# A change to a kernel

A Trainium2 kernel in Tile. Each change is traced through the code before it is run; then its result is given, and at the end why.

## The inputs

The reference program's inputs, by name, type and shape:

~~~text
x: float32 [16, 256, 256]
ctx_1024: float32 [16, 256, 256]
mask_BxS2_bk1: bool [16, 256]
L0_attn_A: float32 [64, 64]
L0_attn_Bm: float32 [256, 64]
L0_attn_W_imp: float32 [256, 64]
L0_attn_W_router: float32 [64, 256]
L0_attn_compress: float32 [64, 256, 128]
L0_attn_K: float32 [8192, 128]
L0_attn_V: float32 [8192, 256]
L0_xattn_Wq: float32 [256, 1024]
L0_xattn_Wkv: float32 [256, 2048]
L0_xattn_Wo: float32 [1024, 256]
L0_xattn_bo: float32 [256]
L0_ffn_controller: float32 [256, 32, 4]
L0_ffn_f1: float32 [256, 32, 4, 32]
L0_ffn_bias: float32 [32, 4, 32]
L0_ffn_f2: float32 [32, 4, 32, 256]
~~~

## The kernel

This version passes the check below. Parts that the changes do not touch are left out, as marked.

~~~python
from contextlib import ExitStack
from functools import partial
import concourse.bass as bass
import concourse.tile as tile
from concourse import mybir
from concourse._compat import with_exitstack
F32 = mybir.dt.float32
FR = mybir.dt.float32r
BF = mybir.dt.bfloat16
U32 = mybir.dt.uint32
U8 = mybir.dt.uint8
AF = mybir.ActivationFunctionType
ALU = mybir.AluOpType
AX = mybir.AxisListType
PSUM = bass.MemoryType.PSUM
DRAM = bass.MemoryType.DRAM
B, S, D, T = 16, 256, 256, 4096
NT = T // 128
R, NC, NK, SD = 128, 64, 8192, 64
H, DH = 16, 64
E5 = 148.4131591025766
EM5 = 0.006737946999085467
@with_exitstack
def decoder(ctx, tc, x, xT, cT, mT, A, AT, BmT, WiT, WrT, comp, KT, V, Wq, Wkv, Wo, bo,
            ctl, f1, fb, f2, ident, tie, bd4, out):
    nc = tc.nc
    vec, act, pool, pe, sp = nc.vector, nc.scalar, nc.gpsimd, nc.tensor, nc.sync
    def mm3(ps, lh, ll, rh, rl, start, stop):
        pe.matmul(ps, lh, rh, start=start, stop=False)
        pe.matmul(ps, lh, rl, start=False, stop=False)
        pe.matmul(ps, ll, rh, start=False, stop=stop)
    cst = ctx.enter_context(tc.tile_pool(name="cst", bufs=1))
    dr = ctx.enter_context(tc.tile_pool(name="dr", bufs=1, space=DRAM))
    idt = cst.tile([128, 128], F32, name="idt")
    sp.dma_start(idt, ident)
    mhalf = cst.tile([128, 1], F32, name="mhalf")
    pool.memset(mhalf, -0.5)
    scd = dr.tile([2, B, 128, 128], F32, name="scd")
    wks = dr.tile([128, 2, 2, 2048], F32, name="wks")
    x1d = [dr.tile([256, D], F32, name=f"x1d{b}") for b in range(B)]
    x1td = [dr.tile([128, 2, S], F32, name=f"x1td{b}") for b in range(B)]
    khd = [dr.tile([2, 64, H, S], F32, name=f"khd{p}") for p in range(B // 2)]
    kld = [dr.tile([2, 128, 8, S], F32, name=f"kld{p}") for p in range(B // 2)]
    vsd = [dr.tile([512, 1024], F32, name=f"vsd{p}") for p in range(B // 2)]
    zd = [dr.tile([2, 4, 256], F32, name=f"zd{m}") for m in range(2 * B)]
    rd = [dr.tile([2048], F32, name=f"rd{m}") for m in range(2 * B)]
    x2d = [dr.tile([256, D], F32, name=f"x2d{b}") for b in range(B)]
    pmd = [dr.tile([128, 256], F32, name=f"pmd{b}") for b in range(B)]
    itd = dr.tile([128, 128, D], F32, name="itd")
    def ln_stats(y, sm):
        st = sm.tile([128, 6], F32, name="ln_st", tag="ln_st")
        vec.bn_stats(st, y)
        mv = sm.tile([128, 2], F32, name="ln_mv", tag="ln_mv")
        vec.bn_aggr(mv, st)
        rs = sm.tile([128, 1], F32, name="ln_rs", tag="ln_rs")
        pool.tensor_scalar(rs, mv[:, 1:2], 1e-5, None, ALU.add)
        pool.tensor_tensor(rs, rs, mhalf, ALU.pow)
        return mv, rs
    def ln_apply(dst, y, st):
        vec.tensor_scalar(dst, y, st[0][:, 0:1], st[1], ALU.subtract, ALU.mult)
    def layernorm(dst, y, sm):
        ln_apply(dst, y, ln_stats(y, sm))
    def split(hdst, ldst, f):
        act.copy(hdst, f)
        pool.tensor_tensor(ldst, f, hdst, ALU.subtract)
    def routing(KTh, KTl, wqh, wql):
        with ExitStack() as es:
            ent = lambda **k: es.enter_context(tc.tile_pool(**k))
# ... lines 69 to 75 left out
            bank = lambda p, tag: p.tile([128, 512], F32, name=tag, tag=tag)
            Tk = p1.tile([128, 2, 2, 64], F32, name="sq")
# ... lines 78 to 80 left out
            bmt = p1.tile([64, 256], F32, name="bmt")
            sp.dma_start(bmt, BmT)
            wr = p1.tile([128, 2, 64], F32, name="wr")
            sp.dma_start(wr, WrT.rearrange("(c p) n -> p c n", p=128))
            xf = p1.tile([128, 2, T], F32, name="xf")
            for g in range(8):
                sp.dma_start(xf[:, :, g * 512:(g + 1) * 512], xT[:, g * 512:(g + 1) * 512].rearrange("(c p) t -> p c t", p=128))
            wit = p1.tile([64, 256], F32, name="wit")
            sp.dma_start(wit, WiT)
            hpm = p1.tile([128, 2, 16, 32], F32, name="hpm")
            pool.memset(hpm, 0.0)
            w2 = p1.tile([128, 32], F32, name="w2")
            pool.memset(w2, 0.0)
            def load_comp(c, cf=None):
                if cf is None:
                    cf = cp.tile([128, 2048], F32, name="cf")
                sp.dma_start(cf, comp[:, c * 2048:(c + 1) * 2048])
                cfs.append(cf)
            cfs = []
            for c in range(16):
                kf = kp.tile([128, 512], F32, name="kf", bufs=4)
# ... lines 102 to 106 left out
            for c in range(4):
                kf = kp.tile([128, 512], F32, name="kf", bufs=4)
# ... lines 109 to 111 left out
            for c in range(8):
                kf = kp.tile([128, 512], F32, name="kf", bufs=4)
                t = kp.tile([128, 2, 512], FR, name="wt", bufs=2)
# ... lines 115 to 119 left out
            for k in range(7):
# ... lines 121 to 124 left out
                t1 = p1.tile([128, 2, 2, 64], F32, name=f"sq{k}")
                vec.tensor_copy(t1, ps[:, 0:256].rearrange("p (x a e) -> p x a e", x=2, a=2))
                sq.append(t1)
            def powers(k0, nm):
                st = p1.tile([128, 16, 64], F32, name=f"st{nm}")
                vec.tensor_copy(st[0:64, 0, :], idt[0:64, 0:64])
                vec.tensor_copy(st[64:128, 0, :], idt[64:128, 64:128])
                for k in range(4):
                    m = 1 << k
                    ps = bank(ps_c, "chain")
                    pe.matmul(ps[:, 0:m * 64], sq[k0 + k][0:64, 1].rearrange("p a e -> p (a e)"),
                              st[0:64, 0:m, :].rearrange("p k e -> p (k e)"), start=True, stop=True)
                    vec.tensor_copy(st[:, m:2 * m, :].rearrange("p k e -> p (k e)"), ps[:, 0:m * 64])
                return st
            pB = powers(4, "b")
            W2 = p1.tile([128, 2, 16, 64], F32, name="W2")
# ... lines 141 to 152 left out
            vS = p1.tile([128, 16, 16], F32, name="vS")
# ... lines 154 to 163 left out
            er = p1.tile([128, NT, 64], F32, name="er")
            mx = p1.tile([128, NT], F32, name="mx")
            for g in range(NT // 8):
# ... lines 167 to 172 left out
                rs = p1.tile([128, 512], F32, name="rs", bufs=2)
# ... lines 174 to 189 left out
            hT = p1.tile([64, 16], F32, name="hT")
# ... lines 191 to 206 left out
            nm = p1.tile([128, 1], F32, name="nm")
            vec.tensor_reduce(nm, ips[:, 0:256], AX.X, ALU.max)
            vec.tensor_scalar(nm, nm, -1.0, None, ALU.mult)
            il = p1.tile([128, 256], F32, name="il")
            ss = p1.tile([128, 1], F32, name="ss")
# ... lines 212 to 221 left out
            for i in range(4):
                for hf in range(2):
                    for j in range(4):
                        b = j * 4 + i
                        pe.matmul(nps[j * 32:(j + 1) * 32, 0:64], hpm[:, hf, b, :], er[:, b * 2 + hf, :],
                                  start=(i == 0 and hf == 0), stop=(i == 3 and hf == 1), tile_position=(0, j * 32))
            load_comp(7, er.rearrange("p t n -> p (t n)"))
            nw = p1.tile([128, 2, 64], F32, name="nw")
            rn = p1.tile([128, 1], F32, name="rn")
            vec.tensor_reduce(rn, nps[:, 0:64], AX.X, ALU.add)
            vec.tensor_scalar(rn, rn, 1e-8, None, ALU.add)
            vec.reciprocal(rn, rn)
            vec.tensor_scalar(nw, nps[:, 0:64].unsqueeze(1).broadcast_to([128, 2, 64]), rn, None, ALU.mult)
            wps = bank(ps_a, "hps")
            pe.transpose(wps[:, 0:128], nw.rearrange("p a n -> p (a n)"), idt)
            for g in range(2):
                r = slice(g * 64, g * 64 + 64)
                vec.tensor_copy(w2[r, g * 16:g * 16 + 16].rearrange("n (j i) -> n j i", i=4),
                                wps[r, 0:128].rearrange("n (j q) -> n j q", j=4)[:, :, 0:4])
            scv = scd.rearrange("c b p r -> (c b) (p r)").rearrange("m (g q n) -> m g q n", q=4, n=512)
            for c in range(8):
                so = xf[:, 0, c * 512:(c + 1) * 512]
                ps = bank(ps_s, "scp")
                for q in range(4):
                    pe.matmul(ps[q * 32:(q + 1) * 32, :], w2, cfs[c][:, q * 512:(q + 1) * 512], start=True, stop=True,
                              tile_position=(0, q * 32))
                if c % 2:
                    act.copy(so, ps)
                else:
                    vec.tensor_copy(so, ps)
                if c % 4 == 3:
                    for q in range(4):
                        sp.dma_start(scv[:, c - 3:c + 1, q, :],
                                     xf[q * 32:(q + 1) * 32, 0, (c - 3) * 512:(c + 1) * 512].rearrange("m (g n) -> m g n", n=512))
    def layer_a(wqh, wql):
        with ExitStack() as es:
            ent = lambda **k: es.enter_context(tc.tile_pool(**k))
            kp = ent(name="a_k", bufs=1, side="right")
            KTh = kp.tile([128, NK], FR, name="KTh")
            KTl = kp.tile([128, NK], FR, name="KTl")
# ... lines 262 to 266 left out
            sm = ent(name="a_sm", bufs=6)
            psS = ent(name="psS", bufs=2, space=PSUM)
            psP = ent(name="psP", bufs=2, space=PSUM)
            psQ = ent(name="psQ", bufs=1, space=PSUM)
            psT = ent(name="psT", bufs=1, space=PSUM)
            def evac_split(ps):
                f = tp.tile([128, 512], F32, name="sf", bufs=4)
                t = tp.tile([128, 2, 512], FR, name="st", bufs=2)
                act.copy(f, ps)
                split(t[:, 0, :], t[:, 1, :], f)
                return t.bitcast(F32)
            cts = [None]
            vw_ = {}
            def load_pair(p):
                cth = tp.tile([128, 2, 512], FR, name="cth")
                ctl_ = tp.tile([128, 2, 512], FR, name="ctl")
                for dc in range(2):
                    f = tp.tile([128, 512], F32, name="sf", bufs=4)
                    sp.dma_start(f, cT[dc * 128:(dc + 1) * 128, p * 512:(p + 1) * 512])
                    split(cth[:, dc, :], ctl_[:, dc, :], f)
                cts[0] = cth, ctl_
            def k_unit(p, c):
                cth, ctl_ = cts[0]
                w = wp.tile([128, 2, 2, 128], FR, name="kw")
                sp.dma_start(w.bitcast(F32), wks[:, :, :, c * 128:(c + 1) * 128])
                ps = psP.tile([128, 512], F32, name="pj")
                for dc in range(2):
                    mm3(ps, w[:, 0, dc, :], w[:, 1, dc, :], cth[:, dc, :], ctl_[:, dc, :], dc == 0, dc == 1)
                t = evac_split(ps).rearrange("q l (b s) -> q l b s", b=2)
                for hp in range(2):
                    sp.dma_start(khd[p][:, :, 2 * c + hp, :].rearrange("b d s -> d b s"), t[hp * 64:(hp + 1) * 64, 0])
                sp.dma_start(kld[p][:, :, c, :].rearrange("b q s -> q b s"), t[:, 1])
            def v_unit(p, c, tt):
                cth, ctl_ = cts[0]
                if tt == 0:
                    vw_[c] = wp.tile([128, 2, 2, 256], FR, name="vw")
                    sp.dma_start(vw_[c].bitcast(F32), wks[:, :, :, 1024 + c * 256:1280 + c * 256])
                w = vw_[c]
                ps = psP.tile([128, 512], F32, name="pj")
                for k in range(2):
                    tk = slice(tt * 256 + k * 128, tt * 256 + k * 128 + 128)
                    for dc in range(2):
                        mm3(ps[:, k * 256:(k + 1) * 256], cth[:, dc, tk], ctl_[:, dc, tk],
                            w[:, 0, dc, :], w[:, 1, dc, :], dc == 0, dc == 1)
                f = tp.tile([128, 512], F32, name="sf", bufs=4)
                act.copy(f, ps)
                sp.dma_start(vsd[p][tt * 256:(tt + 1) * 256, c * 256:(c + 1) * 256].rearrange("(k q) n -> q k n", q=128),
                             f.rearrange("q (k n) -> q k n", k=2))
            def make_q(b):
                xb = tp.tile([128, 2, 256], F32, name="xb")
                sp.dma_start(xb, xT[:, b * 256:(b + 1) * 256].rearrange("(c p) s -> p c s", p=128))
                sc = tp.tile([128, 2, 128], F32, name="sc")
                sp.dma_start(sc, scd[:, b].rearrange("c p r -> p c r"))
                ps = psQ.tile([128, 512], F32, name="pq")
                for dc in range(2):
                    pe.matmul(ps[:, 0:256], sc[:, dc, :], xb[:, dc, :], start=(dc == 0), stop=(dc == 1))
                qh = tp.tile([128, 256], FR, name="qh", bufs=2)
                ql = tp.tile([128, 256], FR, name="ql", bufs=2)
                qf = tp.tile([128, 256], F32, name="qf")
                act.copy(qf, ps[:, 0:256])
                split(qh, ql, qf)
                qs[b] = qh, ql
            sqr = 1.0 / (float(R) ** 0.5)
            qs, s_, g_, y_ = {}, {}, {}, {}
            def score_chunk(n, c):
                qh, ql = qs[n // 2]
                tk = slice((n % 2) * 128, (n % 2) * 128 + 128)
                if c == 0:
                    s_[n] = ssp[n % 2].tile([128, NK], F32, name="s")
                ps = psS.tile([128, 1024], F32, name="ss")
                for k in range(2):
                    o = slice(c * 1024 + k * 512, c * 1024 + k * 512 + 512)
                    mm3(ps[:, k * 512:(k + 1) * 512], qh[:, tk], ql[:, tk], KTh[:, o], KTl[:, o], True, True)
                act.copy(s_[n][:, c * 1024:(c + 1) * 1024], ps)
            def topk_max(n):
                s = s_[n]
                m8 = sm.tile([128, 8], F32, name="m8")
                vec.max(m8, s)
                w = sm.tile([128, 8], F32, name="w")
                nm = sm.tile([128, 1], F32, name="nm")
                vec.tensor_scalar(nm, m8[:, 0:1], -sqr, None, ALU.mult)
                sw = sm.tile([128, 1], F32, name="sw")
                act.activation(w, m8, AF.Exp, bias=nm, scale=sqr, accum_out=sw)
                g_[n] = m8, w, sw
            def topk_index(n):
                m8, w, sw = g_[n]
                i8 = sm.tile([128, 8], U32, name="i8")
                vec.max_index(i8, m8, s_.pop(n))
                vec.reciprocal(sw, sw)
                vec.tensor_scalar(w, w, sw, None, ALU.mult)
                gs = []
                for k in range(8):
                    g = gp.tile([128, D], F32, name="g")
                    pool.indirect_dma_start(out=g, out_offset=None, in_=V,
                                            in_offset=bass.IndirectOffsetOnAxis(ap=i8[:, k:k + 1], axis=0))
                    gs.append(g)
                g_[n] = gs, w
            def load_x(n):
                y_[n] = tp.tile([128, D], F32, name="y", bufs=3)
                sp.dma_start(y_[n], x[n * 128:n * 128 + 128, :])
            def combine(n):
                gs, w = g_.pop(n)
                y = y_[n]
                if n == N - 1:
                    for k in range(8):
                        vec.scalar_tensor_tensor(y, gs[k], w[:, k:k + 1], y, ALU.mult, ALU.add)
                else:
                    for k in range(8):
                        act.activation(gs[k], gs[k], AF.Copy, scale=w[:, k:k + 1])
                        if k:
                            pool.tensor_tensor(gs[0], gs[0], gs[k], ALU.add)
                    vec.tensor_tensor(y, y, gs[0], ALU.add)
                y_[n] = y, ln_stats(y, sm)
            def finish(n):
                b, tt = n // 2, n % 2
                tk = slice(tt * 128, tt * 128 + 128)
                y, st = y_.pop(n)
                ln_apply(y, y, st)
                sp.dma_start(x1d[b][tk, :], y)
                ps = psT.tile([128, 512], F32, name="pt")
                for dc in range(2):
                    pe.transpose(ps[:, dc * 128:(dc + 1) * 128], y[:, dc * 128:(dc + 1) * 128], idt)
                f = tp.tile([128, 2, 128], F32, name="x1f", bufs=2)
                act.copy(f, ps[:, 0:256].rearrange("p (c t) -> p c t", c=2))
                sp.dma_start(x1td[b][:, :, tk], f)
            make_q(0)
            make_q(1)
            for c in range(8):
                score_chunk(0, c)
            N = 2 * B
            for n in range(N + 2):
# ... lines 398 to 422 left out
                if 0 <= n - 1 < N:
                    combine(n - 1)
                if n % 2 == 1 and (n + 1) // 2 + 1 < B:
                    make_q((n + 1) // 2 + 1)
    def layer_b(wqh, wql):
        with ExitStack() as es:
            ent = lambda **k: es.enter_context(tc.tile_pool(**k))
            lp = ent(name="b_l", bufs=4, side="right")
            ep = ent(name="b_e", bufs=4, side="right")
            e1 = ent(name="b_e1", bufs=2)
            cb = ent(name="b_c", bufs=1)
# ... lines 434 to 436 left out
            sm = ent(name="b_sm", bufs=2)
            psE = ent(name="psE", bufs=4, space=PSUM)
            psA = ent(name="psA", bufs=2, space=PSUM)
            psQ = ent(name="psQ", bufs=1, space=PSUM)
            psO = ent(name="psO", bufs=1, space=PSUM)
            mu = cb.tile([128, 2, 16], U8, name="mu")
            sp.dma_start(mu, mT.rearrange("(c p) b -> p c b", p=128))
            ub = cb.tile([128, 2, 16], F32, name="ub")
            vec.tensor_copy(ub, mu)
            vec.tensor_scalar(ub, ub, E5 - EM5, EM5, ALU.mult, ALU.add)
            vts = []
            for k in range(2):
                vts.append(cb.tile([128, 2, 512], F32, name=f"v{k}"))
            on = cb.tile([128, 32], F32, name="on")
            pool.memset(on, 1.0)
            qk, uz_, o_, x1_, z_, x1T, es_ = {}, {}, {}, {}, {}, {}, {}
            def load_batch(b):
                xh = e1.tile([128, 2, 256], FR, name="x1Th")
                xl = e1.tile([128, 2, 256], FR, name="x1Tl")
                xf = e1.tile([128, 2, 256], F32, name="x1Tf", bufs=1)
                sp.dma_start(xf, x1td[b])
                split(xh, xl, xf)
                x1T[b] = xh, xl
            def load_x1(b):
                x1 = e1.tile([128, 2, D], F32, name="x1", bufs=3)
                sp.dma_start(x1, x1d[b].rearrange("(c p) d -> p c d", p=128))
                pool.tensor_tensor(x1, x1, bob.unsqueeze(1).broadcast_to([128, 2, D]), ALU.add)
                x1_[b] = x1
            def load_quarter(i):
                b, g = i // 4, i % 4
                p, k = b // 2, b % 2
                if g == 0:
                    load_batch(b)
                hs = slice(g * 4, g * 4 + 4)
                k1 = lp.tile([128, 4, 256], FR, name="k1")
                k2 = lp.tile([128, 2, 256], FR, name="k2")
                for hf in range(2):
                    sp.dma_start(k1.bitcast(F32)[hf * 64:(hf + 1) * 64], khd[p][k, :, hs, :])
                sp.dma_start(k2.bitcast(F32), kld[p][k, :, g * 2:g * 2 + 2, :])
                q1 = lp.tile([128, 4, 256], FR, name="q1")
                xh, xl = x1T[b]
                ps = psQ.tile([128, 512], F32, name="pq")
                for c in range(2):
                    w = slice((2 * g + c) * 128, (2 * g + c) * 128 + 128)
                    for dc in range(2):
                        mm3(ps[:, c * 256:(c + 1) * 256], wqh[:, dc, w], wql[:, dc, w], xh[:, dc, :], xl[:, dc, :], dc == 0, dc == 1)
                pv = ps.rearrange("p (c s) -> p c s", c=2)
                for hp in range(2):
                    r, o = slice(hp * 64, hp * 64 + 64), slice(64 - hp * 64, 128 - hp * 64)
                    act.copy(q1[r, hp::2, :], pv[r])
                    vec.tensor_tensor(q1[o, hp::2, :], pv[r], q1[r, hp::2, :], ALU.subtract)
                qk[i] = q1, k1, k2
            def load_v(m):
                b, g = m // 2, m % 2
                p, o = b // 2, (b % 2) * 256
                sp.dma_start(vts[m % 2], vsd[p][o:o + 256, g * 512:(g + 1) * 512].rearrange("(c j) n -> j c n", j=128))
            def scores(m, pr):
                b = m // 2
                q1, k1, k2 = qk[2 * m + pr // 2]
                pq = pr % 2
                e = ep.tile([128, 1024], F32, name="e")
                pss = [psE.tile([128, 2, 256], F32, name=f"sps{a}", bufs=2) for a in range(2)]
                for jc in range(2):
                    j = slice(jc * 128, jc * 128 + 128)
                    for hp in range(2):
                        pe.matmul(pss[hp][:, jc, :], k1[:, pq * 2 + hp, j], q1[:, pq * 2 + hp, :], start=True, stop=False)
                    for hp in range(2):
                        hs = slice(hp * 64, hp * 64 + 64)
                        pe.matmul(pss[hp][:, jc, :], k2[hs, pq, j], q1[hs, pq * 2 + hp, :], start=False, stop=True)
                for hp in range(2):
                    act.activation(e.rearrange("p (c a s) -> p a c s", c=2, a=2)[:, hp], pss[hp], AF.Exp, scale=DH ** -0.5)
                for jc in range(2):
                    w = e[:, jc * 512:(jc + 1) * 512]
                    vec.tensor_scalar(w, w, ub[:, jc, b:b + 1], EM5, ALU.min, ALU.max)
                es = ep.tile([128, 512], F32, name="es")
                pool.tensor_tensor(es, e[:, 0:512], e[:, 512:1024], ALU.add)
                return e, es
            def weigh(m, pr, e, es):
                v = vts[m % 2]
                if pr == 0:
                    uz_[m] = up.tile([128, 4, 512], F32, name="uz")
                av = psA.tile([128, 512], F32, name="av")
                for jc in range(2):
                    for hp in range(2):
                        h = pr * 2 + hp
                        pe.matmul(av[hp * 64:(hp + 1) * 64, 0:256], v[:, jc, h * 64:(h + 1) * 64],
                                  e[:, jc * 512 + hp * 256:jc * 512 + hp * 256 + 256], start=(jc == 0), stop=(jc == 1))
                if pr % 2 == 0:
                    es_[m] = es
                    act.copy(uz_[m][:, pr, 0:256], av[:, 0:256])
                else:
                    for q in range(4):
                        pe.matmul(av[q * 32:(q + 1) * 32, 256:512], on, (es_[m], es)[q // 2][:, (q % 2) * 256:(q % 2) * 256 + 256],
                                  start=True, stop=True, tile_position=(0, q * 32))
                    act.copy(uz_[m][:, pr, :], av)
                if pr == 3:
                    for q in range(4):
                        sp.dma_start(zd[m][:, q:q + 1].rearrange("c q n -> q c n"), uz_[m][q * 32:q * 32 + 1, 1::2, 256:512])
            def z_load(m):
                z_[m] = sm.tile([128, 16], F32, name="z")
                sp.dma_start(z_[m], zd[m].rearrange("c q n -> (c q n)").rearrange("(p n) -> p n", p=128))
            def z_inv(m):
                z = z_.pop(m)
                vec.reciprocal(z, z)
                sp.dma_start(rd[m].rearrange("(p n) -> p n", p=128), z)
            def r_load(m):
                z_[m] = op.tile([128, 4, 256], F32, name="rz", bufs=1)
                for hp in range(2):
                    sp.dma_start(z_[m][hp * 64:(hp + 1) * 64],
                                 rd[m].rearrange("(a c h n) -> h a c n", a=1, h=2, n=256)[hp].broadcast_to([64, 4, 256]))
            def norm(m):
                oh = op.tile([128, 4, 256], FR, name="oh", bufs=3)
                ol = op.tile([128, 4, 256], FR, name="ol", bufs=3)
                of = op.tile([128, 4, 256], F32, name="of", bufs=1)
                vec.tensor_tensor(of, uz_.pop(m)[:, :, 0:256], z_.pop(m), ALU.mult)
                split(oh, ol, of)
                o_[m] = oh, ol
            tl_ = {}
            def tail(b, qt):
                x1 = x1_[b]
                halves = [o_[2 * b], o_[2 * b + 1]]
                if qt == 0:
                    tl_[b] = [op.tile([128, 2, 256], FR, name="x2Th", bufs=1), op.tile([128, 2, 256], FR, name="x2Tl", bufs=1)], []
                ts_ = slice(qt * 128, qt * 128 + 128)
                ps = psO.tile([128, 512], F32, name="po")
                for c in range(8):
                    oh, ol = halves[c // 4]
                    mm3(ps[:, 0:256], oh[:, c % 4, ts_], ol[:, c % 4, ts_], woh[:, c, :], wol[:, c, :], c == 0, c == 7)
                y = op.tile([128, D], F32, name="y")
                vec.tensor_tensor(y, ps[:, 0:256], x1[:, qt, :], ALU.add)
                layernorm(y, y, sm)
                tl_[b][1].append(y)
            def tail_t(b, qt):
                x2T, ys = tl_[b]
                y = ys[qt]
                ts_ = slice(qt * 128, qt * 128 + 128)
                sp.dma_start(x2d[b][ts_, :], y)
                pt = psO.tile([128, 512], F32, name="po")
                for dc in range(2):
                    pe.transpose(pt[:, dc * 128:(dc + 1) * 128], y[:, dc * 128:(dc + 1) * 128], idt)
                ptv = pt[:, 0:256].rearrange("p (c t) -> p c t", c=2)
                act.copy(x2T[0][:, :, ts_], ptv)
                vec.tensor_tensor(x2T[1][:, :, ts_], ptv, x2T[0][:, :, ts_], ALU.subtract)
            def tail_r(b):
                x2T, _ = tl_.pop(b)
                ps = psO.tile([128, 512], F32, name="po")
                for dc in range(2):
                    mm3(ps[:, 0:256], cth[:, dc, :], ctl_[:, dc, :], x2T[0][:, dc, :], x2T[1][:, dc, :], dc == 0, dc == 1)
                lg = op.tile([128, 8, 32], F32, name="lg", bufs=1)
                vec.tensor_tensor(lg, ps[:, 0:256].rearrange("p (g t) -> p g t", t=32),
                                  tieb.unsqueeze(1).broadcast_to([128, 8, 32]), ALU.add)
                gm = sm.tile([128, 8], F32, name="gm")
                vec.tensor_reduce(gm, lg, AX.X, ALU.max)
                vec.tensor_tensor(lg, lg, gm.unsqueeze(2).broadcast_to([128, 8, 32]), ALU.is_equal)
                sp.dma_start(pmd[b], lg.rearrange("p g t -> p (g t)"))
            M = 2 * B
            pend = []
# ... lines 594 to 604 left out
            for i in range(4 * M + 14):
                m, pr = i // 4, i % 4
                if i == 3:
                    cth = cw.tile([128, 2, 128], FR, name="cth")
                    ctl_ = cw.tile([128, 2, 128], FR, name="ctl")
                    f = e1.tile([128, 1024], F32, name="e")
                    fv = f[:, 0:256].rearrange("p (c n) -> p c n", c=2)
                    sp.dma_start(fv, ctl.rearrange("(c p) n -> p c n", p=128))
                    act.copy(cth, fv)
                    vec.tensor_tensor(ctl_, fv, cth, ALU.subtract)
                    bob = cw.tile([128, D], F32, name="bob")
                    sp.dma_start(bob, bo.rearrange("(a d) -> a d", a=1).broadcast_to([128, D]))
                    tieb = cw.tile([128, 32], F32, name="tieb")
                    sp.dma_start(tieb, tie.rearrange("(a d) -> a d", a=1).broadcast_to([128, 32]))
                    woh = cw.tile([128, 8, 256], FR, name="woh")
                    wol = cw.tile([128, 8, 256], FR, name="wol")
                    for c in range(2):
                        f = e1.tile([128, 1024], F32, name="e")
                        fv = f.rearrange("p (c n) -> p c n", c=4)
                        sp.dma_start(fv, Wo[c * 512:(c + 1) * 512, :].rearrange("(c p) n -> p c n", p=128))
                        act.copy(woh[:, 4 * c:4 * c + 4, :], fv)
                        vec.tensor_tensor(wol[:, 4 * c:4 * c + 4, :], fv, woh[:, 4 * c:4 * c + 4, :], ALU.subtract)
                if i % 8 == 7 and i // 8 < B:
                    load_x1(i // 8)
# ... lines 629 to 632 left out
                if m < M:
                    pend.append((m, pr) + scores(m, pr))
                if len(pend) > 2 or (m >= M and pend):
                    weigh(*pend.pop(0))
                for j in jobs.pop(i, []):
                    j()
    def layer_f():
        with ExitStack() as es:
            ent = lambda **k: es.enter_context(tc.tile_pool(**k))
            cf = ent(name="f_c", bufs=1)
            dp = ent(name="f_d", bufs=2)
            wk = ent(name="f_w", bufs=2)
            sm = ent(name="f_sm", bufs=3)
            psD = ent(name="psD", bufs=2, space=PSUM)
            psI = ent(name="psI", bufs=2, space=PSUM)
            psN = ent(name="psN", bufs=2, space=PSUM)
            psT = ent(name="psT", bufs=2, space=PSUM)
            m4 = cf.tile([128, 4], F32, name="m4")
            sp.dma_start(m4, bd4)
            fbt = cf.tile([128, 32], F32, name="fbt")
            sp.dma_start(fbt, fb)
            pn = cf.tile([128, NT, 128], BF, name="pn")
            for b in range(B):
                pm = wk.tile([128, 256], F32, name="pm")
                sp.dma_start(pm, pmd[b])
                for tt in range(2):
                    ps = psT.tile([128, 512], F32, name="pt")
                    pe.transpose(ps[:, 0:128], pm[:, tt * 128:(tt + 1) * 128], idt)
                    act.copy(pn[:, b * 2 + tt, :], ps[:, 0:128])
            for hf in range(2):
                dsp = dp.tile([128, 2, 64, 128], F32, name="dsp")
                for t in range(NT):
                    xf = wk.tile([128, D], F32, name="xf", bufs=3)
                    sp.dma_start(xf, x2d[t // 2][(t % 2) * 128:(t % 2) * 128 + 128])
                    xs = wk.tile([128, 2, D], FR, name="xs", bufs=3)
                    act.copy(xs[:, 0], xf)
                    pool.tensor_tensor(xs[:, 1], xf, xs[:, 0], ALU.subtract)
                    bdt = wk.tile([128, 4, 64], FR, name="bdt")
                    vec.tensor_tensor(bdt, pn[:, t, hf * 64:hf * 64 + 64].unsqueeze(1).broadcast_to([128, 4, 64]),
                                      m4.unsqueeze(2).broadcast_to([128, 4, 64]), ALU.mult)
                    ps = psD.tile([128, 2, 256], F32, name="pd")
                    for dc in range(2):
                        for hl in range(2):
                            pe.matmul(ps[:, dc, :], xs[:, hl, dc * 128:(dc + 1) * 128], bdt.rearrange("p g e -> p (g e)"),
                                      start=(hl == 0), stop=(hl == 1))
                    src = ps.rearrange("p c (g e) -> p c e g", g=4)
                    if t % 2 == 0:
                        act.copy(dsp[:, :, :, t * 4:t * 4 + 4], src)
                    else:
                        vec.tensor_copy(dsp[:, :, :, t * 4:t * 4 + 4], src)
                for k in range(16):
                    kb = hf * 16 + k
                    f1t = wk.tile([128, 2, 128], F32, name="f1t", bufs=3)
                    sp.dma_start(f1t, f1[:, kb * 128:(kb + 1) * 128].rearrange("(c p) n -> p c n", p=128))
                    f2f = wk.tile([128, D], F32, name="f2f", bufs=3)
                    sp.dma_start(f2f, f2[kb * 128:(kb + 1) * 128, :])
                    f2h = wk.tile([128, D], FR, name="f2h")
                    f2l = wk.tile([128, D], FR, name="f2l")
                    act.copy(f2h, f2f)
                    pool.tensor_tensor(f2l, f2f, f2h, ALU.subtract)
                    ps = psI.tile([128, 128], F32, name="pi")
                    for e in range(4):
                        for dc in range(2):
                            pe.matmul(ps[e * 32:(e + 1) * 32, :], f1t[:, dc, e * 32:(e + 1) * 32],
                                      dsp[:, dc, k * 4 + e, :], start=(dc == 0), stop=(dc == 1),
                                      tile_position=(0, e * 32))
                    inn = wk.tile([128, 128], F32, name="inn")
                    act.activation(inn, ps, AF.Relu, bias=fbt[:, kb:kb + 1])
                    ih = wk.tile([128, 128], F32, name="ih")
                    vec.tensor_copy(ih.bitcast(FR), inn)
                    il = wk.tile([128, 128], F32, name="il")
                    pool.tensor_tensor(il, inn, ih, ALU.subtract)
                    bh = wk.tile([128, 4, 128], FR, name="bh")
                    bl = wk.tile([128, 4, 128], FR, name="bl")
                    for eng, dst, src in ((vec, bh, ih), (pool, bl, il)):
                        eng.tensor_tensor(dst, src.unsqueeze(1).broadcast_to([128, 4, 128]),
                                          m4.unsqueeze(2).broadcast_to([128, 4, 128]), ALU.mult)
                    it = wk.tile([128, 4, D], F32, name="it")
                    for e2 in range(2):
                        pq = psN.tile([128, 2, 256], F32, name="pn")
                        for e in range(2):
                            mm3(pq[:, e, :], bh[:, e2 * 2 + e, :], bl[:, e2 * 2 + e, :], f2h, f2l, True, True)
                        if e2 == 0:
                            act.copy(it[:, 0:2, :], pq)
                        else:
                            vec.tensor_copy(it[:, 2:4, :], pq)
                    sp.dma_start(itd[:, kb * 4:kb * 4 + 4, :], it)
            for t in range(NT):
                pm = wk.tile([128, 128], F32, name="pm2", bufs=3)
                sp.dma_start(pm, pmd[t // 2][:, (t % 2) * 128:(t % 2) * 128 + 128])
                ii = wk.tile([128, 4, D], F32, name="ii", bufs=3)
                sp.dma_start(ii, itd[t * 4:(t + 1) * 4].rearrange("g e d -> e g d"))
                x2 = wk.tile([128, D], F32, name="x2", bufs=3)
                sp.dma_start(x2, x2d[t // 2][(t % 2) * 128:(t % 2) * 128 + 128, :])
                ps = psT.tile([128, 512], F32, name="pt")
                for g in range(4):
                    pe.matmul(ps[g * 32:(g + 1) * 32, 0:256], pm[:, g * 32:(g + 1) * 32], ii[:, g, :], start=True, stop=True,
                              tile_position=(0, g * 32))
                y = wk.tile([128, D], F32, name="y", bufs=3)
                vec.tensor_tensor(y, ps[:, 0:256], x2, ALU.add)
                layernorm(y, y, sm)
                sp.dma_start(out[t * 128:(t + 1) * 128, :], y)
    with tc.tile_pool(name="wq", bufs=1, side="right") as qp:
        wqh = qp.tile([128, 2, 1024], FR, name="wqh")
        wql = qp.tile([128, 2, 1024], FR, name="wql")
        layer_a(wqh, wql)
        layer_b(wqh, wql)
    layer_f()
def kernel(x, ctx_1024, mask_BxS2_bk1, L0_attn_A, L0_attn_Bm, L0_attn_W_imp, L0_attn_W_router, L0_attn_compress,
           L0_attn_K, L0_attn_V, L0_xattn_Wq, L0_xattn_Wkv, L0_xattn_Wo, L0_xattn_bo, L0_ffn_controller,
           L0_ffn_f1, L0_ffn_bias, L0_ffn_f2):
    import numpy as np
    import concourse.bacc as bacc
    from concourse.bass_utils import run_bass_kernel_spmd
    a = lambda v: np.asarray(v)
    x2 = a(x).reshape(T, D)
    host = {
        "x": x2,
        "xT": x2.T,
        "cT": a(ctx_1024).reshape(T, D).T,
        "mT": a(mask_BxS2_bk1).T,
# ... lines 754 to 765 left out
        "ctl": a(L0_ffn_controller).reshape(D, 128),
        "f1": a(L0_ffn_f1).reshape(D, 4096),
        "fb": a(L0_ffn_bias).reshape(32, 128).T,
        "f2": a(L0_ffn_f2).reshape(4096, D),
        "ident": np.eye(128, dtype=np.float32),
        "tie": np.linspace(0.0, 1e-06, 32, dtype=np.float32),
# ... lines 772 to 775 left out
    for name, v in host.items():
        v = np.ascontiguousarray(v)
        arrays[f"in_{name}_dram"] = v
        args.append(nc.dram_tensor(f"in_{name}_dram", v.shape, mybir.dt.from_np(v.dtype), kind="ExternalInput").ap())
    args.append(nc.dram_tensor("out_0_dram", (T, D), F32, kind="ExternalOutput").ap())
    with tile.TileContext(nc, schedule_with_timeline_sim=True) as tc:
        decoder(tc, *args)
    r = run_bass_kernel_spmd(nc, [arrays], core_ids=[0])
    return r.results[0]["out_0_dram"].reshape(B, S, D)
~~~

## The check

Each version is built for the chip and then run in the instruction-level simulator with its race detector on. The run must end, and the outputs must be finite and agree with the reference within bounds. A version can fail by a data race, a semaphore race, a deadlock, NaN or inf, wrong values, a read of memory that it has not written, or a refusal by the build. The simulator fills memory that was never written with NaN and refuses most reads of bytes that still belong to an earlier tile. Tile gives a tile its slot at its first write; tiles of one tag take their slots in the order in which the code first writes them, while other ready work may be reordered; a deadlock over slots is found when the kernel is built.

## Change 1, to the kernel above

~~~diff
--- before.py
+++ after.py
@@ -639,99 +639,111 @@
     def layer_f():
         with ExitStack() as es:
             ent = lambda **k: es.enter_context(tc.tile_pool(**k))
-            cf = ent(name="f_c", bufs=1)
-            dp = ent(name="f_d", bufs=2)
-            wk = ent(name="f_w", bufs=2)
+            pp = ent(name="f_p", bufs=12, side="right")
+            dp = ent(name="f_d", bufs=2, side="right")
+            wk = ent(name="f_w", bufs=3)
             sm = ent(name="f_sm", bufs=3)
+            dd = ent(name="f_dd", bufs=1)
             psD = ent(name="psD", bufs=2, space=PSUM)
+            psT = ent(name="psT", bufs=2, space=PSUM)
+            psN = ent(name="psN", bufs=2, space=PSUM)
             psI = ent(name="psI", bufs=2, space=PSUM)
-            psN = ent(name="psN", bufs=2, space=PSUM)
-            psT = ent(name="psT", bufs=2, space=PSUM)
-            m4 = cf.tile([128, 4], F32, name="m4")
+            m4 = wk.tile([128, 4], F32, name="m4", bufs=1)
             sp.dma_start(m4, bd4)
-            fbt = cf.tile([128, 32], F32, name="fbt")
+            fbt = wk.tile([128, 32], F32, name="fbt", bufs=1)
             sp.dma_start(fbt, fb)
-            pn = cf.tile([128, NT, 128], BF, name="pn")
-            for b in range(B):
-                pm = wk.tile([128, 256], F32, name="pm")
-                sp.dma_start(pm, pmd[b])
-                for tt in range(2):
-                    ps = psT.tile([128, 512], F32, name="pt")
-                    pe.transpose(ps[:, 0:128], pm[:, tt * 128:(tt + 1) * 128], idt)
-                    act.copy(pn[:, b * 2 + tt, :], ps[:, 0:128])
-            for hf in range(2):
-                dsp = dp.tile([128, 2, 64, 128], F32, name="dsp")
-                for t in range(NT):
-                    xf = wk.tile([128, D], F32, name="xf", bufs=3)
-                    sp.dma_start(xf, x2d[t // 2][(t % 2) * 128:(t % 2) * 128 + 128])
-                    xs = wk.tile([128, 2, D], FR, name="xs", bufs=3)
-                    act.copy(xs[:, 0], xf)
-                    pool.tensor_tensor(xs[:, 1], xf, xs[:, 0], ALU.subtract)
-                    bdt = wk.tile([128, 4, 64], FR, name="bdt")
-                    vec.tensor_tensor(bdt, pn[:, t, hf * 64:hf * 64 + 64].unsqueeze(1).broadcast_to([128, 4, 64]),
-                                      m4.unsqueeze(2).broadcast_to([128, 4, 64]), ALU.mult)
-                    ps = psD.tile([128, 2, 256], F32, name="pd")
+            pm_, x2_, dsp_, dd_ = {}, {}, {}, {}
+            def disp(h, eh, i):
+                t = h * 16 + i
+                b, tk = t // 2, slice((t % 2) * 128, (t % 2) * 128 + 128)
+                if i == 0:
+                    dsp_[h, eh] = dp.tile([128, 2, 64, 64], F32, name="dsp")
+                dsp = dsp_[h, eh]
+                if eh == 0:
+                    if t % 2 == 0:
+                        pm_[b] = pp.tile([128, 256], F32, name="pm")
+                        sp.dma_start(pm_[b], pmd[b])
+                    x2_[t] = wk.tile([128, D], F32, name="x2", bufs=24)
+                    sp.dma_start(x2_[t], x2d[b][tk])
+                xs = wk.tile([128, 2, D], FR, name="xs")
+                act.copy(xs[:, 0], x2_[t])
+                pool.tensor_tensor(xs[:, 1], x2_[t], xs[:, 0], ALU.subtract)
+                er = slice(eh * 64, eh * 64 + 64)
+                pt = psT.tile([128, 512], F32, name="pt")
+                pe.transpose(pt[:, 0:64], pm_[b][er, tk], idt[er, er])
+                bdt = pp.tile([128, 4, 64], FR, name="bdt", bufs=3)
+                vec.tensor_tensor(bdt, pt[:, 0:64].unsqueeze(1).broadcast_to([128, 4, 64]),
+                                  m4.unsqueeze(2).broadcast_to([128, 4, 64]), ALU.mult)
+                ps = psD.tile([128, 2, 256], F32, name="pd")
+                for dc in range(2):
+                    for hl in range(2):
+                        pe.matmul(ps[:, dc, :], xs[:, hl, dc * 128:(dc + 1) * 128], bdt.rearrange("p g e -> p (g e)"),
+                                  start=(hl == 0), stop=(hl == 1))
+                src = ps.rearrange("p c (g e) -> p c e g", g=4)
+                if i % 2 == 0:
+                    act.copy(dsp[:, :, :, i * 4:i * 4 + 4], src)
+                else:
+                    vec.tensor_copy(dsp[:, :, :, i * 4:i * 4 + 4], src)
+            def ffn(h, eh, k):
+                kb = eh * 16 + k
+                dsp = dsp_[h, eh]
+                if kb == 0:
+                    dd_[h] = dd.tile([128, 64, D], F32, name="dd")
+                f1t = wk.tile([128, 2, 128], F32, name="f1t", bufs=4)
+                sp.dma_start(f1t, f1[:, kb * 128:(kb + 1) * 128].rearrange("(c p) n -> p c n", p=128))
+                f2t = wk.tile([128, D], F32, name="f2t", bufs=4)
+                sp.dma_start(f2t, f2[kb * 128:(kb + 1) * 128, :])
+                ps = psI.tile([128, 512], F32, name="pi")
+                for e in range(4):
                     for dc in range(2):
-                        for hl in range(2):
-                            pe.matmul(ps[:, dc, :], xs[:, hl, dc * 128:(dc + 1) * 128], bdt.rearrange("p g e -> p (g e)"),
-                                      start=(hl == 0), stop=(hl == 1))
-                    src = ps.rearrange("p c (g e) -> p c e g", g=4)
-                    if t % 2 == 0:
-                        act.copy(dsp[:, :, :, t * 4:t * 4 + 4], src)
-                    else:
-                        vec.tensor_copy(dsp[:, :, :, t * 4:t * 4 + 4], src)
-                for k in range(16):
-                    kb = hf * 16 + k
-                    f1t = wk.tile([128, 2, 128], F32, name="f1t", bufs=3)
-                    sp.dma_start(f1t, f1[:, kb * 128:(kb + 1) * 128].rearrange("(c p) n -> p c n", p=128))
-                    f2f = wk.tile([128, D], F32, name="f2f", bufs=3)
-                    sp.dma_start(f2f, f2[kb * 128:(kb + 1) * 128, :])
-                    f2h = wk.tile([128, D], FR, name="f2h")
-                    f2l = wk.tile([128, D], FR, name="f2l")
-                    act.copy(f2h, f2f)
-                    pool.tensor_tensor(f2l, f2f, f2h, ALU.subtract)
-                    ps = psI.tile([128, 128], F32, name="pi")
-                    for e in range(4):
-                        for dc in range(2):
-                            pe.matmul(ps[e * 32:(e + 1) * 32, :], f1t[:, dc, e * 32:(e + 1) * 32],
-                                      dsp[:, dc, k * 4 + e, :], start=(dc == 0), stop=(dc == 1),
-                                      tile_position=(0, e * 32))
-                    inn = wk.tile([128, 128], F32, name="inn")
-                    act.activation(inn, ps, AF.Relu, bias=fbt[:, kb:kb + 1])
-                    ih = wk.tile([128, 128], F32, name="ih")
-                    vec.tensor_copy(ih.bitcast(FR), inn)
-                    il = wk.tile([128, 128], F32, name="il")
-                    pool.tensor_tensor(il, inn, ih, ALU.subtract)
-                    bh = wk.tile([128, 4, 128], FR, name="bh")
-                    bl = wk.tile([128, 4, 128], FR, name="bl")
-                    for eng, dst, src in ((vec, bh, ih), (pool, bl, il)):
-                        eng.tensor_tensor(dst, src.unsqueeze(1).broadcast_to([128, 4, 128]),
-                                          m4.unsqueeze(2).broadcast_to([128, 4, 128]), ALU.mult)
-                    it = wk.tile([128, 4, D], F32, name="it")
-                    for e2 in range(2):
-                        pq = psN.tile([128, 2, 256], F32, name="pn")
-                        for e in range(2):
-                            mm3(pq[:, e, :], bh[:, e2 * 2 + e, :], bl[:, e2 * 2 + e, :], f2h, f2l, True, True)
-                        if e2 == 0:
-                            act.copy(it[:, 0:2, :], pq)
-                        else:
-                            vec.tensor_copy(it[:, 2:4, :], pq)
-                    sp.dma_start(itd[:, kb * 4:kb * 4 + 4, :], it)
-            for t in range(NT):
-                pm = wk.tile([128, 128], F32, name="pm2", bufs=3)
-                sp.dma_start(pm, pmd[t // 2][:, (t % 2) * 128:(t % 2) * 128 + 128])
-                ii = wk.tile([128, 4, D], F32, name="ii", bufs=3)
-                sp.dma_start(ii, itd[t * 4:(t + 1) * 4].rearrange("g e d -> e g d"))
-                x2 = wk.tile([128, D], F32, name="x2", bufs=3)
-                sp.dma_start(x2, x2d[t // 2][(t % 2) * 128:(t % 2) * 128 + 128, :])
+                        pe.matmul(ps[e * 32:(e + 1) * 32, 0:64], f1t[:, dc, e * 32:(e + 1) * 32],
+                                  dsp[:, dc, k * 4 + e, :], start=(dc == 0), stop=(dc == 1), tile_position=(0, e * 32))
+                inn = wk.tile([128, 64], F32, name="inn")
+                act.activation(inn, ps[:, 0:64], AF.Relu, bias=fbt[:, kb:kb + 1])
+                bd = wk.tile([128, 4, 64], F32, name="bd")
+                (vec if k % 2 else pool).tensor_tensor(bd, inn.unsqueeze(1).broadcast_to([128, 4, 64]),
+                                                       m4.unsqueeze(2).broadcast_to([128, 4, 64]), ALU.mult)
+                pq = psN.tile([128, 2, D], F32, name="pq")
+                for e2 in range(2):
+                    pe.matmul(pq[:, e2, :], bd[:, e2 * 2:e2 * 2 + 2, :].rearrange("p e g -> p (e g)"), f2t, start=True, stop=True)
+                it = wk.tile([128, 2, D], F32, name="it", bufs=4)
+                if k % 2:
+                    act.copy(it, pq)
+                else:
+                    vec.tensor_copy(it, pq)
+                for e2 in range(2):
+                    sp.dma_start(dd_[h][kb * 4 + e2 * 2:kb * 4 + e2 * 2 + 2], it[:, e2, :])
+            def combine(h, i):
+                t = h * 16 + i
+                b, o = t // 2, (t % 2) * 128
                 ps = psT.tile([128, 512], F32, name="pt")
                 for g in range(4):
-                    pe.matmul(ps[g * 32:(g + 1) * 32, 0:256], pm[:, g * 32:(g + 1) * 32], ii[:, g, :], start=True, stop=True,
-                              tile_position=(0, g * 32))
-                y = wk.tile([128, D], F32, name="y", bufs=3)
-                vec.tensor_tensor(y, ps[:, 0:256], x2, ALU.add)
+                    pe.matmul(ps[g * 32:(g + 1) * 32, 0:256], pm_[b][:, o + g * 32:o + g * 32 + 32], dd_[h][:, i * 4 + g, :],
+                              start=True, stop=True, tile_position=(0, g * 32))
+                y = wk.tile([128, D], F32, name="y")
+                vec.tensor_tensor(y, ps[:, 0:256], x2_[t], ALU.add)
                 layernorm(y, y, sm)
                 sp.dma_start(out[t * 128:(t + 1) * 128, :], y)
+            for eh in range(2):
+                for i in range(16):
+                    disp(0, eh, i)
+            for k in range(16):
+                ffn(0, 0, k)
+            for k in range(16):
+                ffn(0, 1, k)
+                if k % 2:
+                    disp(1, 0, k // 2)
+            for k in range(16):
+                combine(0, k)
+                if k % 2:
+                    disp(1, 0, 8 + k // 2)
+            for k in range(16):
+                ffn(1, 0, k)
+                disp(1, 1, k)
+            for k in range(16):
+                ffn(1, 1, k)
+            for k in range(16):
+                combine(1, k)
     with tc.tile_pool(name="wq", bufs=1, side="right") as qp:
         wqh = qp.tile([128, 2, 1024], FR, name="wqh")
         wql = qp.tile([128, 2, 1024], FR, name="wql")
~~~

### Trace

**Step 1. Hunks in order.**
- Pools: `f_c` goes. `pp` (12) and `dp` (2) are on the right, `wk` (3), `sm` and `dd` (1) on the left. PSUM pools `psD`, `psT`, `psN`, `psI` keep two buffers each.
- `m4` and `fbt` move into `wk` with `bufs=1`. `pn` and its preload loop are removed.
- `disp(h, eh, i)`: keeps `pm` and `x2` resident, transposes half of `pm` into `pt`, builds `bdt`, fills a `[128, 2, 64, 64]` `dsp`.
- `ffn(h, eh, k)`: tokens come in halves of 64 groups. It uses plain F32 matmuls, a block-diagonal `bd`, and SBUF-to-SBUF DMAs into `dd` in place of `itd`.
- `combine(h, i)`: reads `pm_`, `dd_`, `x2_`, then layernorm and `out`.
- Driver loops: interleave `disp(1, ...)` with `ffn` and `combine` of half 0.

**Step 2. SBUF space.** In bytes per partition, `pp` is 12 × 1024 + 3 × 1024 = 15360. `dp` is 2 × 32768 = 65536. `wk` is 32 + 128 + 24576 (`x2`) + 6144 (`xs`) + 4096 + 4096 + 768 (`inn`) + 3072 (`bd`) + 8192 (`it`) + 3072 (`y`) = 54176. `sm` is 288, `dd` is 65536, `cst` is 544. The total is 201440. The old layer came to 131072 + 8352 + 62976 + 288 + 544 = 203232, so the new one is smaller, and it is about 11,400 below about 212,800. Space is sufficient.

**Step 3. PSUM.** `pd`, `pt`, `pq` and `pi` are each 2 KiB per partition, one bank, twice: 8 banks. `pt` has one shape, `[128, 512]`, in both `disp` and `combine`, so the shared tag is sound.

**Step 4. The half transpose.** `pe.transpose(pt[:, 0:64], pm_[b][er, tk], idt[er, er])`. For eh = 1 the input is partitions 64 to 127 by 128 tokens, and the identity is the diagonal block at 64:128, which is itself an identity. Both operands start at partition 64; the output is 128 tokens by 64 experts. Is a K = 64 operand at partition 64 with 128 outputs legal without `tile_position`? `scores` issues `k2[hs, pq, j]` against `q1[hs, ...]` with exactly that geometry into 128 partitions. A different row tile writing the same bank would be a hazard if concurrent, but successive transposes alternate over two `pt` slots, and a slot returns only after `bdt` has read it. Input and output are both F32, so the write rule for PSUM holds.

**Step 5. `bdt` and dispatch.** `vec.tensor_tensor(bdt, pt[...], m4...)` has one PSUM and one SBUF tensor input, which the Trainium skill allows on VectorE. The output is FR, as is `xs`. In `ps[:, dc, :]`, dc = 0 finishes with `stop` before dc = 1 starts; clearing the bank's bits at dc = 1 leaves the finished data intact. `src` is `p c e g`, 128 × 2 × 64 × 4, and the target `dsp[:, :, :, i*4:i*4+4]` has the same shape. For i = 0 columns 0 to 3, i = 7 columns 28 to 31, i = 15 columns 60 to 63: all 64 are written before `ffn` reads them.

**Step 6. First FFN matmul.** For kb = 0, e = 3: lhsT is `f1t[:, dc, 96:128]`, rhs is `dsp[:, dc, 3, :]` with 64 columns, and the output is partitions 96 to 127 with `tile_position=(0, 96)`. Four quadrants have independent groups. For eh = 1, kb = 16 + k indexes `f1` and `fbt`, while `dsp` uses local k·4 + e from 0 to 63. The last trip is kb = 31, column 31 of 32. The indices agree with the half of the experts in `er`.

**Step 7. Second FFN matmul.** `bd[(e n), e', g]` equals `inn` where e = e' and zero elsewhere. Its slice of two e' flattens contiguously to 128 columns. The product sums over n only for e', so `pq` row e'·64 + g holds expert e2·2 + e', group g. GpSimd reads only `inn` and `m4`, both SBUF; `pq` is evacuated by act or vec. The F32 operands carry no split, so precision does not fall.

**Step 8. The DMA into `dd`.** `sp.dma_start(dd_[h][kb*4 + e2*2:kb*4 + e2*2 + 2], it[:, e2, :])` has destination 2 × 64 × 256 and source 128 × 256. Both hold 32768 elements, and source row e'·64 + g maps in order to destination (e', g). Does a side step partitions in a later dimension? The destination's dim 0 is two partitions and the rest stays in one row of 65536 bytes; the source's dim 0 is 128 partitions. The rule about later dims is kept. Whether the builder insists on equal shapes is not stated in the printed lines; the Trainium skill describes k as the largest number dividing both sides' slowest dims (here 2), and reports DMAs whose two sides' dims were split differently. At 1 KiB runs the descriptor count is far below 65,535. This remains a residual doubt, not a finding.

**Step 9. Coverage of `dd`.** kb = 0 writes partitions 0 to 3, kb = 15 writes 60 to 63, kb = 31 writes 124 to 127, each over all 64 groups. `combine(0, 0)` comes after both `ffn(0, 0)` and `ffn(0, 1)`. Its rhs `dd_[h][:, i*4+g, :]` covers 128 written experts, with i = 15, g = 3 at group 63. No unwritten read arises.

**Step 10. Slots of `pm` and `x2`.** Half 0 takes 8 `pm` and 16 `x2`. During `ffn(0, 1)`, `disp(1, 0, 0..7)` brings b = 8 to 11 and t = 16 to 23: exactly 12 and 24. The next tiles come at k = 1 of the combine loop: `disp(1, 0, 8)` takes t = 24, b = 12. The oldest `pm_[0]` was last read by `combine(0, 1)`, just before in the code, and `x2_[0]` by `combine(0, 0)`. At k = 5, b = 13 reuses `pm_[1]`, last read by `combine(0, 3)`. At k = 15, t = 31 reuses `x2_[7]`, last read by `combine(0, 7)`. Every release precedes its need.

**Step 11. Slots of `dsp` and `dd`.** `dsp(1, 0)` is first written after `ffn(0, 0, 15)`, the last reader of `dsp(0, 0)`. `dsp(1, 1)` starts in the `ffn(1, 0)` loop, after `ffn(0, 1, 15)`. `dd_[1]` is first written by `ffn(1, 0, 0)`, after `combine(0, 15)`. None of these waits points forward, so no cycle over slots follows. `bdt`, `xs`, `it`, `inn` and `bd` die within their own call.

**Step 12. Combine and removed blocks.** `o` is 0 or 128, matching `tk`; the lhsT is 128 experts by 32 tokens and the output is a quadrant. `y` adds `x2_[t]`, which `disp` never modifies. Eh = 1 finds `pm_` and `x2_` from eh = 0 of the same h: (0, 0) precedes (0, 1), and (1, 0) precedes (1, 1). Removing `pn` removes no needed wait, since `pm` comes straight from `pmd`. `itd` stays allocated but unused.

**Step 13. Weighing.** No certain fault appears. The riskiest new access is the reshaping DMA into `dd`, and its agreeing element count and order close the values, with builder shape checks the remaining doubt. The tight 12 and 24 slot counts close on the `combine` calls preceding each reuse. The forecast is a pass, with a build refusal as the likeliest alternative.

Verdict before the run: it passes the check (chance of passing: 82 in 100).

### Result

The version passed the check.

## Why change 1 passed

A near version deadlocked:

~~~text
DeadlockException: Deadlock detected!
Tile pm_16090 (needed by I-16091, InstDMACopy from kernel.py::665) is waiting for a slot of tag 'pm' (without tag= or offset=, a tile's tag is its name) of pool 'f_p' (bufs=12); all of that tag's slots are held by pm_14895, pm_14927, pm_14959, pm_14991, pm_15023, pm_15055, pm_15087, pm_15119, pm_15770, pm_15850, pm_15930, pm_16010.
[cut]
~~~

From that version to this one:

~~~diff
--- before.py
+++ after.py
@@ -732,11 +732,15 @@
             for k in range(16):
                 ffn(0, 1, k)
-                disp(1, 0, k)
+                if k % 2:
+                    disp(1, 0, k // 2)
             for k in range(16):
                 combine(0, k)
+                if k % 2:
+                    disp(1, 0, 8 + k // 2)
+            for k in range(16):
+                ffn(1, 0, k)
                 disp(1, 1, k)
-            for eh in range(2):
-                for k in range(16):
-                    ffn(1, eh, k)
+            for k in range(16):
+                ffn(1, 1, k)
             for k in range(16):
                 combine(1, k)
~~~

The riskiest place is the slot count: `pm` has `bufs=12` and `x2` has `bufs=24`. Half 0 holds 8 `pm` and 16 `x2` until `combine(0, k)` reads them last. In `ffn(0, 1, k)`, `if k % 2: disp(1, 0, k // 2)` adds b = 8 to 11 and t = 16 to 23, filling both exactly.

`disp(1, 0, 8 + k // 2)` sits after `combine(0, k)`. At k = 1 it needs a 13th `pm` and a 25th `x2`; `combine(0, 0)` and `combine(0, 1)`, written before it, free `pm_[0]` and `x2_[0]`. Later reuses trail their last readers likewise.

The near version called `disp(1, 0, k)` inside `ffn(0, 1, k)`. At k = 8 that asks for `pm` of b = 12 before any `combine`. Its message agrees: `pm_16090` waits and twelve tiles hold all slots, eight from `pm_14895` to `pm_15119` and four from `pm_15770`.

The message does not name the return edge. The printed calls give one, `pt`: tiles of one tag are first written in code order, so a `pt` of `combine` follows the `pt` of that `disp`, which needs the waiting `pm`. This follows from the slot-order rule stated in the check; the build stopped there, so no program existed to reach a chip.

The trace in hindsight. Step 10 decided it: twelve `pm`, twenty-four `x2`, and reuse only after the last `combine` reader. Its trips recount correctly: k = 1 gives t = 24, b = 12; k = 5 gives b = 13; k = 15 gives t = 31. Step 2 recounts to 201440 bytes, about 11,400 below about 212,800. The pass settles, for the builder and simulator, the doubt in step 8 about a 128 × 256 source and a 2 × 64 × 256 destination. Step 7 needed the left-out lines for the values of `bd4`. The trace did not spell out the shared `pt` tag as the edge that would close a cycle.

To carry over. When tiles are kept resident across interleaved phases, count the live tiles of each tag at each call in code order, and check that the last reader of the oldest stands before the call that needs one slot more wherever the two calls share another tag, as they share `pt` here.
